# A change to a kernel

A Trainium2 kernel in Tile for eight cores. Each change is traced through the code before it is run; then its result is given, and at the end why.

## The inputs

From the reference program:

~~~python
kernel_name = 'mk_prb_d1_jaxref_r4_f2f730'
~~~

The reference program's inputs, by name, type and shape, before any split over the cores:

~~~text
L0_attn_x: bfloat16 [16, 512, 256]
L0_attn_Wq: bfloat16 [256, 256]
L0_attn_Wk: bfloat16 [256, 256]
L0_attn_Wv: bfloat16 [256, 256]
L0_attn_Wo: bfloat16 [256, 256]
L0_ffn_router_w: bfloat16 [32, 256]
L0_ffn_router_bias: bfloat16 [32]
L0_ffn_gate_w: bfloat16 [32, 128, 256]
L0_ffn_up_w: bfloat16 [32, 128, 256]
L0_ffn_down_w: bfloat16 [32, 256, 128]
L0_ffn_sgate_w: bfloat16 [512, 256]
L0_ffn_sup_w: bfloat16 [512, 256]
L0_ffn_sdown_w: bfloat16 [256, 512]
~~~

## The kernel

This version passes the check below.

~~~python
import math
from contextlib import ExitStack
from concourse import mybir, bass
from concourse.libnrt import ArmIdentity, get_dma_mask_from_physical
BF = mybir.dt.bfloat16
F32 = mybir.dt.float32
I32 = mybir.dt.int32
U32 = mybir.dt.uint32
U16 = mybir.dt.uint16
F16 = mybir.dt.float16
A = mybir.ActivationFunctionType
OP = mybir.AluOpType
AX = mybir.AxisListType
GRP = [list(range(8))]
def input_shard_spec():
    return {"L0_attn_x": (("core_a", "core_b", "hbm"), None, None)}
def kernel(tc, ins, outs):
    nc = tc.nc
    out = outs[0]
    x_d = ins["L0_attn_x"][:, :, :].rearrange("b t d -> (b t) d")
    w_d = {k: ins["L0_" + k] for k in ("attn_Wq", "attn_Wk", "attn_Wv", "attn_Wo", "ffn_router_w", "ffn_router_bias",
                                       "ffn_gate_w", "ffn_up_w", "ffn_down_w", "ffn_sgate_w", "ffn_sup_w", "ffn_sdown_w")}
    with tc.sbuf_pool(name="c", bufs=1) as cp, tc.sbuf_pool(name="w", bufs=2) as wp:
        xt = cp.tile([128, 8, 256], BF, name="xt")
        for b in range(2):
            nc.sync.dma_start(out=xt[:, 4 * b:4 * b + 4, :], in_=x_d[512 * b:512 * b + 512, :].rearrange("(j p) d -> p j d", p=128))
        def load_n(eng, name, src, c, tag=None):
            t = (wp.tile([128, c, src.shape[1]], BF, name=name, tag=tag, bufs=12) if tag else
                 cp.tile([128, c, src.shape[1]], BF, name=name))
            eng.dma_start(out=t[:], in_=src.rearrange("(c p) d -> p c d", p=128))
            return t
        rw = cp.tile([32, 256], BF, name="rw")
        nc.sync.dma_start(out=rw[:], in_=w_d["ffn_router_w"][:, :])
        rb = cp.tile([128, 32], BF, name="rb")
        nc.sync.dma_start(out=rb[:], in_=w_d["ffn_router_bias"][:].partition_broadcast(128))
        wkN = load_n(nc.scalar, "wkN", w_d["attn_Wk"][:, :], 2)
        wqN = load_n(nc.scalar, "wqN", w_d["attn_Wq"][:, :], 2)
        wvN = load_n(nc.scalar, "wvN", w_d["attn_Wv"][:, :], 2)
        dum = cp.tile([128, 1], F32, name="dum")
        nc.vector.memset(dum[:], 0.0)
        nc.scalar.activation(dum[:], dum[:], A.Sin)
        xT = cp.tile([128, 2, 1024], BF, name="xT")
        for c in range(2):
            nc.sync.dma_start_transpose(out=xT[:, c, :], in_=x_d[:, c * 128:(c + 1) * 128])
        gT = cp.tile([128, 2, 4096], BF, name="gT")
        uT = cp.tile([128, 2, 4096], BF, name="uT")
        dT = cp.tile([128, 1, 8192], BF, name="dT")
        g_d = w_d["ffn_gate_w"][:, :, :].rearrange("e h d -> (e h) d")
        u_d = w_d["ffn_up_w"][:, :, :].rearrange("e h d -> (e h) d")
        d_d = w_d["ffn_down_w"][:, :, :].rearrange("e d h -> (e d) h")
        for o in range(4):
            for (t, src) in ((gT, g_d), (uT, u_d)):
                for c in range(2):
                    nc.sync.dma_start_transpose(out=t[:, c, 1024 * o:1024 * o + 1024], in_=src[1024 * o:1024 * o + 1024, c * 128:(c + 1) * 128])
            for c in range(2):
                r = 2048 * o + 1024 * c
                nc.sync.dma_start_transpose(out=dT[:, 0, r:r + 1024], in_=d_d[r:r + 1024, :])
        sgN = load_n(nc.sync, "sgN", w_d["ffn_sgate_w"][:, :], 4, "xg")
        suN = load_n(nc.sync, "suN", w_d["ffn_sup_w"][:, :], 4, "xg")
        sdN = load_n(nc.sync, "sdN", w_d["ffn_sdown_w"][:, :], 2, "xg")
        woN = load_n(nc.sync, "woN", w_d["attn_Wo"][:, :], 2)
        z = cp.tile([128, 128], BF, name="z")
        nc.vector.memset(z[:], 0.0)
        ident = cp.tile([128, 128], BF, name="ident")
        nc.gpsimd.affine_select(out=ident[:], in_=z[:], pattern=[[-1, 128]], compare_op=OP.not_equal, fill=1.0,
                                base=0, channel_multiplier=1)
        pi = cp.tile([128, 2], I32, name="pi")
        nc.gpsimd.iota(pi[:, 0:1], pattern=[[0, 1]], base=0, channel_multiplier=1)
        ti = wp.tile([128, 512], I32, name="ti", tag="y")
        nc.gpsimd.iota(ti[:], pattern=[[1, 512]], base=0, channel_multiplier=0)
        ones = cp.tile([128, 128], BF, name="ones")
        nc.vector.memset(ones[:], 1.0)
        cmask = cp.tile([128, 128], BF, name="cmask")
        nc.gpsimd.affine_select(out=cmask[:], in_=ones[:], pattern=[[1, 128]], compare_op=OP.is_ge, fill=0.0,
                                base=0, channel_multiplier=-1)
        onh = cp.tile([128, 128], F16, name="onh")
        nc.vector.memset(onh[:], 1.0)
        tri = cp.tile([128, 128], F16, name="tri")
        nc.gpsimd.affine_select(out=tri[:], in_=onh[:], pattern=[[1, 128]], compare_op=OP.is_gt, fill=0.0,
                                base=0, channel_multiplier=-1)
        pm = cp.tile([128, 2], I32, name="pm")
        nc.vector.tensor_scalar(out=pm[:, 0:1], in0=pi[:, 0:1], scalar1=7, scalar2=None, op0=OP.bitwise_and)
        nc.vector.tensor_scalar(out=pm[:, 1:2], in0=pi[:, 0:1], scalar1=16, scalar2=None, op0=OP.bitwise_and)
        pf = cp.tile([128, 4], F32, name="pf")
        nc.vector.tensor_scalar(out=pf[:, 0:1], in0=pm[:, 0:1], scalar1=-0.125, scalar2=None, op0=OP.mult)
        nc.vector.tensor_scalar(out=pf[:, 1:2], in0=pm[:, 1:2], scalar1=-0.25 / 16, scalar2=0.25,
                                op0=OP.mult, op1=OP.add)
        nc.vector.memset(pf[:, 2:3], 10000.0)
        ve = cp.tile([128, 8], F32, name="ve")
        mh = cp.tile([128, 4], F32, name="mh")
        nc.vector.memset(mh[:], -0.5)
        nc.gpsimd.tensor_tensor(out=pf[:, 3:4], in0=pf[:, 2:3], in1=pf[:, 0:1], op=OP.pow)
        nc.vector.tensor_scalar(out=pf[:, 3:4], in0=pf[:, 3:4], scalar1=1.0 / (2 * math.pi), scalar2=None, op0=OP.mult)
        ang = wp.tile([128, 512], F32, name="ang", tag="y")
        nc.vector.tensor_scalar(out=ang[:], in0=ti[:], scalar1=pf[:, 3:4], scalar2=pf[:, 1:2], op0=OP.mult, op1=OP.add)
        cs = cp.tile([128, 512], F32, name="cs")
        nc.vector.tensor_scalar(out=cs[:], in0=ang[:], scalar1=12582912.0, scalar2=None, op0=OP.add)
        const_last = nc.vector.scalar_tensor_tensor(out=ang[:], in0=cs[:], scalar=12582912.0, in1=ang[:], op0=OP.subtract, op1=OP.subtract)
        id2i = cp.tile([128, 16], I32, name="id2i")
        nc.gpsimd.iota(id2i[:], pattern=[[256, 4], [0, 4]], base=0, channel_multiplier=2)
        id2 = cp.tile([128, 16], F16, name="id2")
        nc.vector.tensor_copy(out=id2[:], in_=id2i[:])
        iorep = cp.tile([128, 128, 16], F16, name="iorep")
        m16a = cp.tile([128, 8], F16, name="m16a")
        m16 = cp.tile([128, 8], F16, name="m16")
        s16 = cp.tile([128, 8, 16], F16, name="s16")
        s16r = cp.tile([128, 16], F32, name="s16r")
        fold = cp.tile([128, 4, 2, 16], BF, name="fold")
        i4 = ident[:].rearrange("p (a b c) -> p a b c", a=4, b=2)
        foldm = fold[:].rearrange("p a b c -> p (a b c)")
        wqE = cp.tile([128, 2, 512], BF, name="wqE")
        wkE = cp.tile([128, 2, 512], BF, name="wkE")
        wvT = cp.tile([128, 2, 256], BF, name="wvT")
        woT = cp.tile([128, 2, 256], BF, name="woT")
        sgT = cp.tile([128, 2, 512], BF, name="sgT")
        suT = cp.tile([128, 2, 512], BF, name="suT")
        sdT = cp.tile([128, 4, 256], BF, name="sdT")
        rwT = cp.tile([128, 2, 32], BF, name="rwT")
        xn = cp.tile([128, 8, 256], BF, name="xn")
        xnT = cp.tile([128, 2, 512, 2], BF, name="xnT")
        vaug = cp.tile([128, 8, 16, 17], BF, name="vaug")
        res = xn
        acc = cp.tile([128, 8, 256], F32, name="acc")
        st = cp.tile([128, 8, 6], F32, name="st")
        mv = cp.tile([128, 8, 2], F32, name="mv")
        rstd = cp.tile([128, 8], F32, name="rstd")
        nmr = cp.tile([128, 8], F32, name="nmr")
        idx = cp.tile([128, 2, 32, 8], U16, name="idx")
        swr = cp.tile([128, 32], F32, name="swr")
        rbf = cp.tile([128, 32], F32, name="rbf")
        sli = cp.tile([128, 8, 4], I32, name="sli")
        dg = cp.tile([128, 8, 128, 4], BF, name="dg")
        RL = cp.tile([128, 2, 4, 4, 4], F32, name="RL")
        with tc.psum_pool(name="pS", bufs=2) as pS, tc.psum_pool(name="pY", bufs=1) as pY, tc.psum_pool(name="pO", bufs=1) as pO, \
                tc.tile_pool(name="dr", bufs=1, space=bass.MemoryType.DRAM) as dr, ExitStack() as stk:
            gu_cm = ExitStack()
            pM = gu_cm.enter_context(tc.psum_pool(name="pM", bufs=2))
            yd = [dr.tile([4096, 256], BF, name="yd%d" % b) for b in range(2)]
            dve_last = [None]
            rts = {}
            s4s = {}
            pool_last = [None]
            def layernorm(b):
                js = slice(4 * b, 4 * b + 4)
                for j in range(4 * b, 4 * b + 4):
                    nc.vector.bn_stats(out=st[:, j, :], in_=xt[:, j, :])
                    nc.vector.bn_aggr(out=mv[:, j, :], in_=st[:, j, :])
                nc.vector.tensor_scalar(out=ve[:, js], in0=mv[:, js, 1], scalar1=1e-5, scalar2=None, op0=OP.add)
                pool_last[0] = nc.gpsimd.tensor_tensor(out=rstd[:, js], in0=ve[:, js], in1=mh[:, 0:4], op=OP.pow)
                nc.vector.scalar_tensor_tensor(out=nmr[:, js], in0=mv[:, js, 0], scalar=-1.0, in1=rstd[:, js], op0=OP.mult, op1=OP.mult)
            def PP(b):
                return pY
            def TG(b):
                return "y"
            def normalize(b):
                for j in range(4 * b, 4 * b + 4):
                    (nc.gpsimd if b else nc.vector).tensor_scalar(out=xn[:, j, :], in0=xt[:, j, :], scalar1=rstd[:, j:j + 1], scalar2=nmr[:, j:j + 1],
                                            op0=OP.mult, op1=OP.add)
                for kt in range(2):
                    pt = (pY if b else pS).tile([128, 4, 128], BF, name="pt", tag="y" if b else "s")
                    for j in range(4):
                        nc.tensor.transpose(pt[:, j, :], xn[:, 4 * b + j, kt * 128:(kt + 1) * 128], ident[:])
                    if True:
                        nc.scalar.activation(xnT[:, b, :, kt], pt[:].rearrange("p j t -> p (j t)"), A.Copy)
            def load_router():
                pt = pY.tile([128, 2, 32], BF, name="ptr", tag="y")
                for kt in range(2):
                    nc.tensor.transpose(pt[:, kt, :], rw[:, kt * 128:(kt + 1) * 128], ident[0:32, 0:32])
                nc.vector.tensor_copy(out=rwT[:], in_=pt[:])
                ps = pY.tile([128, 32], F32, name="psr", tag="y")
                for kt in range(2):
                    nc.tensor.matmul(ps[:], lhsT=ones[:], rhs=rwT[:, kt, :], start=kt == 0, stop=kt == 1)
                nc.vector.tensor_copy(out=swr[:], in_=ps[:])
                nc.vector.tensor_copy(out=rbf[:], in_=rb[:])
            def wtrans(src, nr, nk, pool, tag):
                pt = pool.tile([128, nk, nr * 128], BF, name="ptw", tag=tag)
                for k in range(nk):
                    for r in range(nr):
                        nc.tensor.transpose(pt[:, k, r * 128:r * 128 + 128], src[:, r, k * 128:k * 128 + 128], ident[:])
                return pt
            def ext(src, dst):
                pt = wtrans(src, 2, 2, pS, "s")
                v = pt[:].rearrange("p k (h i) -> p (k h) i", h=16)
                d = dst[:].rearrange("p k (h i) -> p (k h) i", h=16)
                nc.scalar.activation(d[:, :, 0:16], v[:, :, :], A.Copy)
                nc.scalar.activation(d[:, :, 16:24], v[:, :, 8:16], A.Copy, scale=-1.0)
                nc.scalar.activation(d[:, :, 24:32], v[:, :, 0:8], A.Copy)
            def wcopy(src, dst, nr, nk, pool, tag):
                pt = wtrans(src, nr, nk, pool, tag)
                nc.scalar.activation(dst[:], pt[:], A.Copy)
            def route(b, mid=None):
                js = slice(4 * b, 4 * b + 4)
                def bj(t):
                    return t.unsqueeze(1).to_broadcast([128, 4, 32])
                def be(t):
                    return t.unsqueeze(2).to_broadcast([128, 4, 32])
                pr = PP(b).tile([128, 4, 32], F32, name="pr", tag=TG(b))
                for j in range(4):
                    for kt in range(2):
                        nc.tensor.matmul(pr[:, j, :], lhsT=xT[:, kt, (4 * b + j) * 128:(4 * b + j + 1) * 128], rhs=rwT[:, kt, :],
                                         start=kt == 0, stop=kt == 1)
                t1 = wp.tile([128, 4, 32], F32, name="t1")
                lg = wp.tile([128, 4, 32], F32, name="lg")
                nc.vector.tensor_tensor(out=t1[:], in0=bj(swr[:]), in1=be(nmr[:, js]), op=OP.mult)
                nc.vector.tensor_tensor(out=t1[:], in0=t1[:], in1=bj(rbf[:]), op=OP.add)
                nc.vector.tensor_tensor(out=lg[:], in0=pr[:], in1=be(rstd[:, js]), op=OP.mult)
                nc.vector.tensor_tensor(out=lg[:], in0=lg[:], in1=t1[:], op=OP.add)
                mx = wp.tile([128, 4], F32, name="mx")
                nc.vector.tensor_reduce(out=mx[:], in_=lg[:], axis=AX.X, op=OP.max)
                lgl = nc.vector.tensor_tensor(out=lg[:], in0=lg[:], in1=be(mx[:]), op=OP.subtract)
                ex = wp.tile([128, 4, 32], F32, name="ex")
                nc.scalar.activation(ex[:], lg[:], A.Exp)
                if mid is not None:
                    with tc.issue_after(lgl.ins):
                        mid()
                v8 = wp.tile([128, 4, 8], F32, name="v8")
                i8x = wp.tile([128, 4, 8], U32, name="i8x")
                for j in range(4):
                    nc.vector.max(out=v8[:, j, :], in_=ex[:, j, :])
                for j in range(4):
                    nc.vector.max_index(out=i8x[:, j, :], in_max=v8[:, j, :], in_values=ex[:, j, :])
                ek = wp.tile([128, 4, 4], F16, name="ek")
                nc.vector.tensor_copy(out=ek[:], in_=i8x[:, :, 0:4])
                ohe = wp.tile([128, 32, 16], F16, name="ohe")
                nc.vector.tensor_tensor(out=ohe[:], in0=iorep[:, 0:32, :],
                                        in1=ek[:].rearrange("p j k -> p (j k)").unsqueeze(1).to_broadcast([128, 32, 16]), op=OP.is_equal)
                mk2 = wp.tile([128, 32, 4, 2], F16, name="mk2")
                o4 = ohe[:].rearrange("p e (j k) -> p e j k", j=4)
                nc.vector.tensor_tensor(out=mk2[:], in0=o4[:, :, :, 0:2], in1=o4[:, :, :, 2:4], op=OP.add)
                msk = wp.tile([128, 32, 4], F16, name="msk")
                nc.vector.tensor_tensor(out=msk[:], in0=mk2[:, :, :, 0], in1=mk2[:, :, :, 1], op=OP.add)
                prk = PP(b).tile([128, 4, 32], F32, name="prk", tag=TG(b))
                for jj in range(4):
                    for j2 in range(jj + 1):
                        nc.tensor.matmul(prk[:, jj, :], lhsT=tri[:] if j2 == jj else onh[:], rhs=msk[:, :, j2],
                                         start=j2 == 0, stop=j2 == jj)
                ohid = wp.tile([128, 32, 16], F16, name="ohid")
                nc.vector.tensor_tensor(out=ohid[:], in0=ohe[:], in1=id2[:].unsqueeze(1).to_broadcast([128, 32, 16]), op=OP.mult)
                rk1 = wp.tile([128, 32, 4, 4], F16, name="rk1")
                nc.vector.tensor_tensor(out=rk1[:], in0=ohe[:].rearrange("p e (j k) -> p e j k", j=4),
                                        in1=prk[:].rearrange("p j e -> p e j").unsqueeze(3).to_broadcast([128, 32, 4, 4]), op=OP.mult)
                rk = wp.tile([128, 16], F32, name="rk")
                nc.vector.tensor_reduce(out=rk[:], in_=rk1[:].rearrange("p e j k -> p (j k) e"), axis=AX.X, op=OP.add)
                rkh = wp.tile([128, 16], F16, name="rkh")
                nc.vector.tensor_copy(out=rkh[:], in_=rk[:])
                ohc = wp.tile([128, 128, 16], F16, name="ohc", tag="hs")
                nc.vector.tensor_tensor(out=ohc[:], in0=iorep[:], in1=rkh[:].unsqueeze(1).to_broadcast([128, 128, 16]), op=OP.is_equal)
                plt = PP(b).tile([128, 32], F32, name="plt", tag=TG(b))
                for jk in range(16):
                    nc.tensor.matmul(plt[:], lhsT=ohc[:, :, jk], rhs=ohid[:, :, jk], start=jk == 0, stop=jk == 15)
                lm = wp.tile([128, 8, 32], F16, name="lm")
                nc.vector.tensor_tensor(out=lm[:], in0=plt[:].unsqueeze(1).to_broadcast([128, 8, 32]),
                                        in1=m16[:].unsqueeze(2).to_broadcast([128, 8, 32]), op=OP.mult)
                pix = PP(b).tile([128, 8, 32], F32, name="pix", tag=TG(b))
                nc.tensor.matmul(pix[:].rearrange("p a e -> p (a e)"), lhsT=s16[:].rearrange("p a c -> p (a c)"),
                                 rhs=lm[:].rearrange("p a e -> p (a e)"), start=True, stop=True)
                dve_last[0] = nc.vector.tensor_copy(out=idx[:, b].rearrange("p e a -> p a e"), in_=pix[:])
                sl = wp.tile([128, 16], F32, name="sl")
                nc.vector.scalar_tensor_tensor(out=sl[:], in0=ek[:].rearrange("p j k -> p (j k)"), scalar=128.0, in1=rk[:], op0=OP.mult, op1=OP.add)
                nc.vector.tensor_scalar(out=sli[:, js, :], in0=sl[:].rearrange("p (j k) -> p j k", j=4), scalar1=4095.0, scalar2=None, op0=OP.min)
                rts[b] = (ex, v8, msk, rk)
                return ex, v8, ek, rk
            def route_tail(b, ex, v8, ek, rk):
                js = slice(4 * b, 4 * b + 4)
                zz = wp.tile([128, 4], F32, name="zz")
                nc.vector.tensor_reduce(out=zz[:], in_=ex[:], axis=AX.X, op=OP.add)
                s4 = wp.tile([128, 4], F32, name="s4")
                nc.vector.tensor_reduce(out=s4[:], in_=v8[:, :, 0:4], axis=AX.X, op=OP.add)
                nc.vector.scalar_tensor_tensor(out=s4[:], in0=zz[:], scalar=1e-12, in1=s4[:], op0=OP.mult, op1=OP.max)
                nc.vector.reciprocal(out=s4[:], in_=s4[:])
                s4s[b] = s4
                wk = wp.tile([128, 4, 4], BF, name="wk")
                nc.vector.tensor_tensor(out=wk[:], in0=v8[:, :, 0:4], in1=s4[:].unsqueeze(2).to_broadcast([128, 4, 4]), op=OP.mult)
                for j in range(4):
                    nc.vector.tensor_tensor(out=dg[:, 4 * b + j], in0=idrep[:], in1=wk[:, j, :].unsqueeze(1).to_broadcast([128, 128, 4]), op=OP.mult)
            def vproj(b):
                pv = pS.tile([128, 4, 256], F32, name="pv", tag="s")
                for j in range(4):
                    for kt in range(2):
                        nc.tensor.matmul(pv[:, j, :], lhsT=xnT[:, b, j * 128:j * 128 + 128, kt],
                                         rhs=wvT[:, kt, :], start=kt == 0, stop=kt == 1)
                nc.scalar.activation(vaug[:, 4 * b:4 * b + 4, :, 0:16], pv[:].rearrange("p j (h i) -> p j h i", h=16), A.Copy)
            act_last = [None]
            cnt = [0]
            def swiglu(o, p, n):
                th = wp.tile([128, 256], BF, name="th", bufs=3)
                act_last[0] = nc.scalar.activation(th[:, 0:n], p[:, 0, 0:n], A.Silu)
                nc.vector.tensor_tensor(out=o, in0=th[:, 0:n], in1=p[:, 1, 0:n], op=OP.mult)
            def moe_group(b, q):
                xg = wp.tile([128, 512, 2], BF, name="xg", bufs=12)
                nc.gpsimd.indirect_copy(xg[:], xnT[:, b], idx[:, b, 4 * q:4 * q + 4, :].rearrange("p e a -> p (e a)"),
                                        i_know_this_is_slow=True)
                y = wp.tile([128, 4, 256], BF, name="y")
                py = pS.tile([128, 4, 256], F32, name="py", tag="s")
                for e2 in range(2):
                    p = pM.tile([128, 2, 256], F32, name="gu", tag="gu")
                    for (s, w) in ((0, gT), (1, uT)):
                        for ee in range(2):
                            e4 = 2 * e2 + ee
                            e = 4 * q + e4
                            for kt in range(2):
                                nc.tensor.matmul(p[:, s, ee * 128:ee * 128 + 128], lhsT=w[:, kt, e * 128:e * 128 + 128],
                                                 rhs=xg[:, e4 * 128:e4 * 128 + 128, kt], start=kt == 0, stop=kt == 1)
                    hh = wp.tile([128, 256], BF, name="hh", bufs=3)
                    swiglu(hh[:], p, 256)
                    for ee in range(2):
                        e = 4 * q + 2 * e2 + ee
                        nc.tensor.matmul(py[:, 2 * e2 + ee, :], lhsT=hh[:, ee * 128:ee * 128 + 128], rhs=dT[:, 0, e * 256:e * 256 + 256],
                                         start=True, stop=True)
                    if e2 == 0:
                        nc.scalar.activation(y[:, 0:2, :], py[:, 0:2, :], A.Copy)
                    else:
                        nc.vector.tensor_copy(out=y[:, 2:4, :], in_=py[:, 2:4, :])
                nc.sync.dma_start(out=yd[b][512 * q:512 * q + 512, :].rearrange("(e c) d -> c e d", e=4), in_=y[:])
            qs, ks = {}, {}
            def qk(b, g, src=None):
                gs = slice(g * 128, (g + 1) * 128) if isinstance(g, int) else bass.ds(g * 128, 128)
                if b == 0 and src is None:
                    pk = pM.tile([128, 512], F32, name="pk", tag="gu")[:]
                    pq = pM.tile([128, 512], F32, name="pq", tag="gu")[:]
                else:
                    p = pS.tile([128, 2, 512], F32, name="pqk", tag="s")
                    pk, pq = p[:, 0, :], p[:, 1, :]
                for (p, w) in ((pk, wkE), (pq, wqE)):
                    for kt in range(2):
                        nc.tensor.matmul(p, lhsT=w[:, kt, gs], rhs=xnT[:, b, :, kt] if src is None else src[:, :, kt], start=kt == 0, stop=kt == 1)
                kc = wp.tile([128, 512], BF, name="kc")
                qs[b, str(g)] = wp.tile([128, 512], BF, name="qs", tag="qs" if src is None else "xg", bufs=4 if src is None else 12)
                ks[b, str(g)] = wp.tile([128, 512], BF, name="ks", tag="ks" if src is None else "xg", bufs=4 if src is None else 12)
                nc.vector.tensor_tensor(out=kc[:], in0=pk, in1=cs[:], op=OP.mult)
                nc.vector.tensor_tensor(out=qs[b, str(g)][:], in0=pq, in1=cs[:], op=OP.mult)
                p2 = pO.tile([128, 512], F32, name="pk2", tag="o")
                nc.tensor.matmul(p2[:], lhsT=foldm, rhs=kc[:], start=True, stop=True)
                nc.scalar.activation(ks[b, str(g)][:], p2[:], A.Copy)
                return qs[b, str(g)], ks[b, str(g)]
            def attn_group(b, g):
                k_, q_ = ks[b, str(g)], qs[b, str(g)]
                E = wp.tile([128, 4, 1280], BF, name="E")
                eo = [0, 512, 1024, 896]
                def score(dst, h, j):
                    nc.tensor.matmul(dst, lhsT=k_[32 * h:32 * h + 32, 128 * j:128 * j + 128],
                                     rhs=q_[32 * h:32 * h + 32, 128 * j:512], start=True, stop=True)
                for js, n in (((0,), 512), ((1, 3), 512), ((2,), 256)):
                    for hp in range(2):
                        cnt[0] += 1
                        if b and cnt[0] % 3 == 2:
                            ps = p3.tile([128, 2, 512], F32, name="ps", tag="s3")
                        else:
                            ps = pS.tile([128, 2, 512], F32, name="ps", tag="s")
                        o = 0
                        for j in js:
                            for h2 in range(2):
                                score(ps[:, h2, o:o + 512 - 128 * j], 2 * hp + h2, j)
                            o += 512 - 128 * j
                        act_last[0] = nc.scalar.activation(E[:, 2 * hp:2 * hp + 2, eo[js[0]]:eo[js[0]] + n], ps[:, :, 0:n], A.Exp, scale=0.25)
                for j in range(4):
                    nc.vector.tensor_tensor(out=E[:, :, eo[j]:eo[j] + 128], in0=E[:, :, eo[j]:eo[j] + 128],
                                            in1=cmask[:].unsqueeze(1).to_broadcast([128, 4, 128]), op=OP.mult)
                po = pO.tile([128, 4, 4, 17], F32, name="po", tag="o")
                for i in range(4):
                    for h in range(4):
                        for j in range(i + 1):
                            c0 = eo[j] + 128 * (i - j)
                            nc.tensor.matmul(po[:, i, h, :], lhsT=E[:, h, c0:c0 + 128],
                                             rhs=vaug[:, 4 * b + j, 4 * g + h, :], start=j == 0, stop=j == i)
                rl = RL[:, b, g]
                nc.vector.reciprocal(out=rl, in_=po[:, :, :, 16])
                nc.vector.tensor_tensor(out=osb[:, b, :, 4 * g:4 * g + 4, :], in0=po[:, :, :, 0:16],
                                        in1=rl.unsqueeze(3).to_broadcast([128, 4, 4, 16]), op=OP.mult)
            def shared(b):
                hs = wp.tile([128, 4, 512], BF, name="hs")
                for c in range(4):
                    for h in range(2):
                        p = pM.tile([128, 2, 256], F32, name="gu", tag="gu")
                        for (s, w) in ((0, sgT), (1, suT)):
                            for kt in range(2):
                                nc.tensor.matmul(p[:, s, :], lhsT=w[:, kt, c * 128:c * 128 + 128],
                                                 rhs=xnT[:, b, h * 256:h * 256 + 256, kt], start=kt == 0, stop=kt == 1)
                        swiglu(hs[:, c, h * 256:h * 256 + 256], p, 256)
                return hs
            def base(b, hs, yks=None, tiles=range(4)):
                for i in tiles:
                    pc = pY.tile([128, 256], F32, name="pc", tag="y")
                    ts = slice(i * 128, i * 128 + 128)
                    mm = [(hs[:, c, ts], sdT[:, c, :]) for c in range(4)]
                    if yks is not None:
                        mm += [(dg[:, 4 * b + i, :, k], yks[i][:, k, :]) for k in range(4)]
                    for n, (l, r) in enumerate(mm):
                        nc.tensor.matmul(pc[:], lhsT=l, rhs=r, start=n == 0, stop=n == len(mm) - 1)
                    nc.vector.tensor_tensor(out=acc[:, 4 * b + i, :], in0=pc[:], in1=xt[:, 4 * b + i, :], op=OP.add)
            def final(b):
                oT = wp.tile([128, 2, 512], BF, name="oT", bufs=1)
                for kt in range(2):
                    pt = pO.tile([128, 4, 128], BF, name="pt", tag="o")
                    for i in range(4):
                        nc.tensor.transpose(pt[:, i, :], osb[:, b, i, 8 * kt:8 * kt + 8, :], ident[:])
                    nc.vector.tensor_copy(out=oT[:, kt, :], in_=pt[:].rearrange("p j t -> p (j t)"))
                for i in range(0, 4, 2):
                    pf2 = (pY if i else pO).tile([128, 2, 256], F32, name="pf2", tag="y" if i else "o")
                    for ii in range(2):
                        ts = slice((i + ii) * 128, (i + ii) * 128 + 128)
                        for kt in range(2):
                            nc.tensor.matmul(pf2[:, ii, :], lhsT=oT[:, kt, ts], rhs=woT[:, kt, :], start=kt == 0, stop=kt == 1)
                    nc.vector.tensor_tensor(out=res[:, 4 * b + i:4 * b + i + 2, :], in0=pf2[:], in1=acc[:, 4 * b + i:4 * b + i + 2, :], op=OP.add)
            def guard(b):
                ck = wp.tile([128, 80], F32, name="ck")
                rl = RL[:, b].rearrange("p g i h -> p (g i h)")
                nc.vector.tensor_scalar(out=ck[:, 64:80], in0=rts[b][3][:], scalar1=127.5, scalar2=None, op0=OP.is_lt)
                nc.vector.tensor_scalar(out=ck[:, 0:64], in0=rl, scalar1=1e-25, scalar2=None, op0=OP.is_ge)
                nc.vector.scalar_tensor_tensor(out=ck[:, 0:64], in0=rl, scalar=1e25, in1=ck[:, 0:64], op0=OP.is_le, op1=OP.mult)
                cn = wp.tile([128, 1], F32, name="cn")
                nc.vector.tensor_reduce(out=cn[:], in_=ck[:], axis=AX.X, op=OP.add)
                cb = wp.tile([128, 1], BF, name="cb")
                nc.vector.tensor_copy(out=cb[:], in_=cn[:])
                pg = pY.tile([1, 1], F32, name="pg", tag="y")
                nc.tensor.matmul(pg[:], lhsT=cb[:], rhs=ones[:, 0:1], start=True, stop=True)
                ci = wp.tile([1, 1], I32, name="ci")
                nc.vector.tensor_scalar(out=ci[:], in0=pg[:], scalar1=10239.5, scalar2=None, op0=OP.is_ge)
                return nc.values_load(ci[:], min_val=0, max_val=1)
            def fallback(b, hs):
                wd = wp.tile([128, 4, 32], F32, name="wd", bufs=1)
                ex, v8, msk, rk = rts[b]
                nc.vector.tensor_tensor(out=wd[:], in0=ex[:], in1=msk[:].rearrange("p e j -> p j e"), op=OP.mult)
                nc.vector.tensor_tensor(out=wd[:], in0=wd[:], in1=s4s[b][:].unsqueeze(2).to_broadcast([128, 4, 32]), op=OP.mult)
                base(b, hs)
                kio = wp.tile([128, 512], I32, name="kio", tag="y")
                nc.gpsimd.iota(kio[:], pattern=[[1, 512]], base=0, channel_multiplier=0)
                kif = wp.tile([128, 512], F32, name="kif", tag="y")
                nc.vector.tensor_copy(out=kif[:], in_=kio[:])
                thi = wp.tile([128, 4], I32, name="thi", bufs=1)
                nc.gpsimd.iota(thi[:], pattern=[[128, 4]], base=0, channel_multiplier=1)
                thr = wp.tile([128, 4], F32, name="thr", bufs=1)
                nc.vector.tensor_copy(out=thr[:], in_=thi[:])
                with tc.For_i(0, 4) as g:
                    q_, k_ = qk(b, g, xnT[:, b])
                    vg = wp.tile([128, 4, 4, 17], BF, name="vg", tag="th", bufs=3)
                    nc.vector.tensor_copy(out=vg[:], in_=vaug[:, 4 * b:4 * b + 4, bass.ds(g * 4, 4), :])
                    with tc.For_i(0, 4) as i:
                        neg = wp.tile([128, 512], F32, name="neg", tag="E")
                        nc.vector.tensor_scalar(out=neg[:], in0=kif[:], scalar1=thr[:, bass.ds(i, 1)], scalar2=-1e30, op0=OP.is_gt, op1=OP.mult)
                        qi = wp.tile([128, 128], BF, name="qi", tag="th", bufs=3)
                        nc.vector.tensor_copy(out=qi[:], in_=q_[:, bass.ds(i * 128, 128)])
                        og = wp.tile([128, 4, 16], BF, name="og", tag="th", bufs=3)
                        for h in range(4):
                            hs = slice(32 * h, 32 * h + 32)
                            ps = pS.tile([128, 512], F32, name="ps", tag="s")
                            nc.tensor.matmul(ps[:], lhsT=qi[hs, :], rhs=k_[hs, :], start=True, stop=True)
                            sm = wp.tile([128, 512], F32, name="sm", tag="E")
                            nc.vector.tensor_tensor(out=sm[:], in0=ps[:], in1=neg[:], op=OP.add)
                            mx = wp.tile([128, 1], F32, name="amx")
                            nc.vector.tensor_reduce(out=mx[:], in_=sm[:], axis=AX.X, op=OP.max)
                            nm = wp.tile([128, 1], F32, name="anm")
                            nc.gpsimd.tensor_scalar(out=nm[:], in0=mx[:], scalar1=-0.25, scalar2=None, op0=OP.mult)
                            P = wp.tile([128, 512], BF, name="P", tag="hh", bufs=3)
                            nc.scalar.activation(P[:], sm[:], A.Exp, bias=nm[:], scale=0.25)
                            pt = pY.tile([128, 4, 128], BF, name="pt", tag="y")
                            for j in range(4):
                                nc.tensor.transpose(pt[:, j, :], P[:, 128 * j:128 * j + 128], ident[:])
                            PT = wp.tile([128, 4, 128], BF, name="PT", tag="hh", bufs=3)
                            nc.scalar.activation(PT[:], pt[:], A.Copy)
                            po = pO.tile([128, 17], F32, name="po", tag="o")
                            for j in range(4):
                                nc.tensor.matmul(po[:], lhsT=PT[:, j, :], rhs=vg[:, j, h, :], start=j == 0, stop=j == 3)
                            rl = wp.tile([128, 1], F32, name="arl")
                            nc.vector.reciprocal(out=rl[:], in_=po[:, 16:17])
                            nc.scalar.activation(og[:, h, :], po[:, 0:16], A.Copy, scale=rl[:])
                        nc.vector.tensor_copy(out=osb[:, b, bass.ds(i, 1), bass.ds(g * 4, 4), :].rearrange("p i h d -> p (i h) d"), in_=og[:])
                with tc.For_i(0, 32) as e:
                    we = wp.tile([128, 4], F32, name="we")
                    nc.vector.tensor_copy(out=we[:], in_=wd[:, :, bass.ds(e, 1)].rearrange("p i e -> p (i e)"))
                    gu = wp.tile([128, 2, 2, 128], BF, name="gue", tag="xg", bufs=12)
                    nc.vector.tensor_copy(out=gu[:, 0], in_=gT[:, :, bass.ds(e * 128, 128)])
                    nc.vector.tensor_copy(out=gu[:, 1], in_=uT[:, :, bass.ds(e * 128, 128)])
                    de = wp.tile([128, 256], BF, name="de", tag="xg", bufs=12)
                    nc.vector.tensor_copy(out=de[:], in_=dT[:, 0, bass.ds(e * 256, 256)])
                    for h in range(2):
                        p = pS.tile([128, 2, 512], F32, name="gu", tag="s")
                        for s in range(2):
                            for kt in range(2):
                                nc.tensor.matmul(p[:, s, 0:256], lhsT=gu[:, s, kt, :],
                                                 rhs=xnT[:, b, h * 256:h * 256 + 256, kt], start=kt == 0, stop=kt == 1)
                        hh = wp.tile([128, 256], BF, name="hh", tag="hh", bufs=3)
                        th = wp.tile([128, 256], BF, name="th", bufs=3)
                        nc.scalar.activation(th[:], p[:, 0, 0:256], A.Tanh, scale=0.5)
                        sg = wp.tile([128, 256], F32, name="sg", tag="E")
                        nc.vector.scalar_tensor_tensor(out=sg[:], in0=th[:], scalar=1.0, in1=p[:, 0, 0:256], op0=OP.add, op1=OP.mult)
                        nc.vector.scalar_tensor_tensor(out=hh[:], in0=sg[:], scalar=0.5, in1=p[:, 1, 0:256], op0=OP.mult, op1=OP.mult)
                        for ii in range(2):
                            i = 2 * h + ii
                            py = pY.tile([128, 256], F32, name="py", tag="y")
                            nc.tensor.matmul(py[:], lhsT=hh[:, 128 * ii:128 * ii + 128], rhs=de[:], start=True, stop=True)
                            ac = acc[:, 4 * b + i, :]
                            nc.vector.scalar_tensor_tensor(out=ac, in0=py[:], scalar=we[:, i:i + 1], in1=ac, op0=OP.mult, op1=OP.add)
                final(b)
            last = [None]
            def gather(b):
                yks = []
                for i in range(4):
                    yk = wp.tile([128, 4, 256], BF, name="yk", tag="xg", bufs=12)
                    yks.append(yk)
                    for k in range(4):
                        last[0] = nc.gpsimd.indirect_dma_start(out=yk[:, k, :], out_offset=None, in_=yd[b][:, :],
                                                               in_offset=bass.IndirectOffsetOnAxis(ap=sli[:, 4 * b + i, k:k + 1], axis=0))
                return yks
            nc.scalar.activation(cs[:], ang[:], A.Sin, scale=-6.2831845)
            nc.vector.tensor_reduce(out=s16r[:], in_=ident[:].rearrange("p (a b) -> p b a", a=8), axis=AX.X, op=OP.add)
            nc.vector.tensor_copy(out=s16[:], in_=s16r[:].unsqueeze(1).to_broadcast([128, 8, 16]))
            for s in range(2):
                const_last = nc.vector.tensor_tensor(out=fold[:, :, s, :], in0=i4[:, :, 0, :], in1=i4[:, :, 1, :], op=OP.add)
            ext(wkN, wkE)
            ext(wqN, wqE)
            with tc.issue_after(const_last.ins):
                layernorm(0)
                load_router()
            rstd0 = pool_last[0]
            normalize(0)
            wcopy(wvN, wvT, 2, 2, pO, "o")
            with tc.issue_after(rstd0.ins):
                nc.gpsimd.memset(vaug[:, :, :, 16], 1.0)
                nc.gpsimd.tensor_copy(out=iorep[:], in_=ti[:, 0:128].unsqueeze(2).to_broadcast([128, 128, 16]))
                idrep = cp.tile([128, 128, 4], BF, name="idrep")
                nc.gpsimd.affine_select(out=m16a[:], in_=onh[:, 0:8], pattern=[[-16, 8]], compare_op=OP.is_ge, fill=0.0,
                                        base=0, channel_multiplier=1)
                nc.gpsimd.affine_select(out=m16[:], in_=m16a[:], pattern=[[16, 8]], compare_op=OP.is_ge, fill=0.0,
                                        base=15, channel_multiplier=-1)
            osb = wp.tile([128, 2, 4, 16, 16], BF, name="osb", bufs=1)
            qk(0, 0)
            vproj(0)
            rt0 = route(0, lambda: layernorm(1))
            idx0 = dve_last[0]
            qk(0, 1)
            attn_group(0, 0)
            with tc.issue_after(idx0.ins):
                rt1 = route(1)
            normalize(1)
            for g in range(1, 4):
                if g < 3:
                    qk(0, g + 1)
                attn_group(0, g)
            with tc.issue_after(act_last[0].ins):
                for q in range(8):
                    moe_group(0, q)
                wcopy(sgN, sgT, 4, 2, pO, "o")
                wcopy(suN, suT, 4, 2, pO, "o")
                wcopy(sdN, sdT, 2, 4, pO, "o")
                wcopy(woN, woT, 2, 2, pO, "o")
                hs0 = shared(0)
                for q in range(8):
                    moe_group(1, q)
                hs1 = shared(1)
            silu_last = act_last[0]
            gu_cm.close()
            p3 = stk.enter_context(tc.psum_pool(name="p3", bufs=1))
            yA = gather(0)
            yB = gather(1)
            tc.hold_ready_signals(GRP, behind=last[0].ins)
            nc.scalar.activation(idrep[:], ident[:].unsqueeze(2).to_broadcast([128, 128, 4]), A.Copy)
            vproj(1)
            qk(1, 0)
            qk(1, 1)
            with tc.issue_after(dve_last[0].ins):
                route_tail(0, *rt0)
                route_tail(1, *rt1)
            qk(1, 2)
            qk(1, 3)
            base(0, hs0, yA)
            final(0)
            PA = {}
            for k in range(128):
                a = ArmIdentity(k, n=128)
                PA[a.logical] = a.pa
            pid = nc.sync.partition_id()
            def send(pieces):
                for arm in tc.SwitchCoreId([mybir.EngineType.Pool]):
                    r = arm.logical % 8
                    t = PA[arm.logical - r]
                    m = get_dma_mask_from_physical(arm.pa.phys, t.phys)
                    for (d, j0, n, sem) in pieces:
                        cc.remote_dma(d[:, r], res[:, j0:j0 + n, :], remote_sem=sem, pid=t.pnc,
                                      routing_id=t.rid, dma_engine_mask=m)
                    if r == 0:
                        tot = 0
                        for s in range(8):
                            tot += bin(get_dma_mask_from_physical(PA[arm.logical + s].phys, t.phys)).count("1")
                        for (d, j0, n, sem) in pieces:
                            cc.wait_inc(sem, tot, acquire=[d])
                with tc.If(pid == 0):
                    for (d, j0, n, sem) in pieces:
                        bb, j1 = j0 // 4, j0 % 4
                        nc.sync.dma_start(out=out[:, :, :].rearrange("(r b) t d -> b r (t d)", b=2)[bb, :, 32768 * j1:32768 * (j1 + n)].rearrange("r (a f) -> r a f", a=8),
                                          in_=obuf[bb, :, j1:j1 + n].rearrange("r j p d -> r (j p d)").rearrange("r (a f) -> r a f", a=8))
            obuf = nc.dram_tensor("obuf", [2, 8, 4, 128, 256], BF)
            dA, dB = [obuf[b].rearrange("r j p d -> p r j d") for b in range(2)]
            with tc.collective(replica_groups=GRP, shared_outs=[obuf[:, :, :, :, :]], sems=3) as cc:
                for g in range(4):
                    with tc.issue_after(silu_last.ins):
                        attn_group(1, g)
                    if g == 0:
                        ok = guard(0)
                        with tc.If(ok < 1, preferred_fallthrough_block=False):
                            fallback(0, hs0)
                        send([(dA, 0, 4, cc.sems[0])])
                    if g in (1, 2):
                        base(1, hs1, yB, (2 * g - 2, 2 * g - 1))
                ok = guard(1)
                final(1)
                with tc.If(ok < 1, preferred_fallthrough_block=False):
                    fallback(1, hs1)
                send([(dB[:, :, 0:2], 4, 2, cc.sems[1]), (dB[:, :, 2:4], 6, 2, cc.sems[2])])
~~~

## The check

Each version is built for the chip and then run in the instruction-level simulator with its race detector on. The run must end, and the outputs must be finite and agree with the reference within bounds. A version can fail by a data race, a semaphore race, a deadlock, NaN or inf, wrong values, a read of memory that it has not written, or a refusal by the build. The simulator fills memory that was never written with NaN and refuses most reads of bytes that still belong to an earlier tile. Tile gives a tile its slot at its first write; tiles of one tag take their slots in the order in which the code first writes them, while other ready work may be reordered; a deadlock over slots is found when the kernel is built.

## Change 1, to the kernel above

~~~diff
--- before.py
+++ after.py
@@ -333,10 +333,11 @@
                 nc.tensor.matmul(p2[:], lhsT=foldm, rhs=kc[:], start=True, stop=True)
                 nc.scalar.activation(ks[b, str(g)][:], p2[:], A.Copy)
                 return qs[b, str(g)], ks[b, str(g)]
-            def attn_group(b, g):
+            Es = {}
+            eo = [0, 512, 1024, 896]
+            def scores(b, g):
                 k_, q_ = ks[b, str(g)], qs[b, str(g)]
-                E = wp.tile([128, 4, 1280], BF, name="E")
-                eo = [0, 512, 1024, 896]
+                E = Es[b, g] = wp.tile([128, 4, 1280], BF, name="E")
                 def score(dst, h, j):
                     nc.tensor.matmul(dst, lhsT=k_[32 * h:32 * h + 32, 128 * j:128 * j + 128],
                                      rhs=q_[32 * h:32 * h + 32, 128 * j:512], start=True, stop=True)
@@ -356,6 +357,8 @@
                 for j in range(4):
                     nc.vector.tensor_tensor(out=E[:, :, eo[j]:eo[j] + 128], in0=E[:, :, eo[j]:eo[j] + 128],
                                             in1=cmask[:].unsqueeze(1).to_broadcast([128, 4, 128]), op=OP.mult)
+            def pv_group(b, g):
+                E = Es[b, g]
                 po = pO.tile([128, 4, 4, 17], F32, name="po", tag="o")
                 for i in range(4):
                     for h in range(4):
@@ -388,13 +391,16 @@
                     for n, (l, r) in enumerate(mm):
                         nc.tensor.matmul(pc[:], lhsT=l, rhs=r, start=n == 0, stop=n == len(mm) - 1)
                     nc.vector.tensor_tensor(out=acc[:, 4 * b + i, :], in0=pc[:], in1=xt[:, 4 * b + i, :], op=OP.add)
-            def final(b):
-                oT = wp.tile([128, 2, 512], BF, name="oT", bufs=1)
-                for kt in range(2):
-                    pt = pO.tile([128, 4, 128], BF, name="pt", tag="o")
-                    for i in range(4):
-                        nc.tensor.transpose(pt[:, i, :], osb[:, b, i, 8 * kt:8 * kt + 8, :], ident[:])
-                    nc.vector.tensor_copy(out=oT[:, kt, :], in_=pt[:].rearrange("p j t -> p (j t)"))
+            oTs = {}
+            def out_t(b, kt):
+                if kt == 0:
+                    oTs[b] = wp.tile([128, 2, 512], BF, name="oT", bufs=1)
+                pt = pO.tile([128, 4, 128], BF, name="pt", tag="o")
+                for i in range(4):
+                    nc.tensor.transpose(pt[:, i, :], osb[:, b, i, 8 * kt:8 * kt + 8, :], ident[:])
+                nc.vector.tensor_copy(out=oTs[b][:, kt, :], in_=pt[:].rearrange("p j t -> p (j t)"))
+            def proj(b):
+                oT = oTs[b]
                 for i in range(0, 4, 2):
                     pf2 = (pY if i else pO).tile([128, 2, 256], F32, name="pf2", tag="y" if i else "o")
                     for ii in range(2):
@@ -402,6 +408,10 @@
                         for kt in range(2):
                             nc.tensor.matmul(pf2[:, ii, :], lhsT=oT[:, kt, ts], rhs=woT[:, kt, :], start=kt == 0, stop=kt == 1)
                     nc.vector.tensor_tensor(out=res[:, 4 * b + i:4 * b + i + 2, :], in0=pf2[:], in1=acc[:, 4 * b + i:4 * b + i + 2, :], op=OP.add)
+            def final(b):
+                out_t(b, 0)
+                out_t(b, 1)
+                proj(b)
             def guard(b):
                 ck = wp.tile([128, 80], F32, name="ck")
                 rl = RL[:, b].rearrange("p g i h -> p (g i h)")
@@ -423,9 +433,9 @@
                 nc.vector.tensor_tensor(out=wd[:], in0=ex[:], in1=msk[:].rearrange("p e j -> p j e"), op=OP.mult)
                 nc.vector.tensor_tensor(out=wd[:], in0=wd[:], in1=s4s[b][:].unsqueeze(2).to_broadcast([128, 4, 32]), op=OP.mult)
                 base(b, hs)
-                kio = wp.tile([128, 512], I32, name="kio", tag="y")
+                kio = wp.tile([128, 512], I32, name="kio", tag="xg", bufs=12)
                 nc.gpsimd.iota(kio[:], pattern=[[1, 512]], base=0, channel_multiplier=0)
-                kif = wp.tile([128, 512], F32, name="kif", tag="y")
+                kif = wp.tile([128, 512], F32, name="kif", tag="xg", bufs=12)
                 nc.vector.tensor_copy(out=kif[:], in_=kio[:])
                 thi = wp.tile([128, 4], I32, name="thi", bufs=1)
                 nc.gpsimd.iota(thi[:], pattern=[[128, 4]], base=0, channel_multiplier=1)
@@ -436,7 +446,7 @@
                     vg = wp.tile([128, 4, 4, 17], BF, name="vg", tag="th", bufs=3)
                     nc.vector.tensor_copy(out=vg[:], in_=vaug[:, 4 * b:4 * b + 4, bass.ds(g * 4, 4), :])
                     with tc.For_i(0, 4) as i:
-                        neg = wp.tile([128, 512], F32, name="neg", tag="E")
+                        neg = wp.tile([128, 512], F32, name="neg", tag="xg", bufs=12)
                         nc.vector.tensor_scalar(out=neg[:], in0=kif[:], scalar1=thr[:, bass.ds(i, 1)], scalar2=-1e30, op0=OP.is_gt, op1=OP.mult)
                         qi = wp.tile([128, 128], BF, name="qi", tag="th", bufs=3)
                         nc.vector.tensor_copy(out=qi[:], in_=q_[:, bass.ds(i * 128, 128)])
@@ -445,7 +455,7 @@
                             hs = slice(32 * h, 32 * h + 32)
                             ps = pS.tile([128, 512], F32, name="ps", tag="s")
                             nc.tensor.matmul(ps[:], lhsT=qi[hs, :], rhs=k_[hs, :], start=True, stop=True)
-                            sm = wp.tile([128, 512], F32, name="sm", tag="E")
+                            sm = wp.tile([128, 512], F32, name="sm", tag="y")
                             nc.vector.tensor_tensor(out=sm[:], in0=ps[:], in1=neg[:], op=OP.add)
                             mx = wp.tile([128, 1], F32, name="amx")
                             nc.vector.tensor_reduce(out=mx[:], in_=sm[:], axis=AX.X, op=OP.max)
@@ -482,7 +492,7 @@
                         hh = wp.tile([128, 256], BF, name="hh", tag="hh", bufs=3)
                         th = wp.tile([128, 256], BF, name="th", bufs=3)
                         nc.scalar.activation(th[:], p[:, 0, 0:256], A.Tanh, scale=0.5)
-                        sg = wp.tile([128, 256], F32, name="sg", tag="E")
+                        sg = wp.tile([128, 256], F32, name="sg", tag="y")
                         nc.vector.scalar_tensor_tensor(out=sg[:], in0=th[:], scalar=1.0, in1=p[:, 0, 0:256], op0=OP.add, op1=OP.mult)
                         nc.vector.scalar_tensor_tensor(out=hh[:], in0=sg[:], scalar=0.5, in1=p[:, 1, 0:256], op0=OP.mult, op1=OP.mult)
                         for ii in range(2):
@@ -529,14 +539,16 @@
             rt0 = route(0, lambda: layernorm(1))
             idx0 = dve_last[0]
             qk(0, 1)
-            attn_group(0, 0)
+            scores(0, 0)
             with tc.issue_after(idx0.ins):
                 rt1 = route(1)
             normalize(1)
             for g in range(1, 4):
                 if g < 3:
                     qk(0, g + 1)
-                attn_group(0, g)
+                scores(0, g)
+                pv_group(0, g - 1)
+            pv_group(0, 3)
             with tc.issue_after(act_last[0].ins):
                 for q in range(8):
                     moe_group(0, q)
@@ -592,18 +604,25 @@
             obuf = nc.dram_tensor("obuf", [2, 8, 4, 128, 256], BF)
             dA, dB = [obuf[b].rearrange("r j p d -> p r j d") for b in range(2)]
             with tc.collective(replica_groups=GRP, shared_outs=[obuf[:, :, :, :, :]], sems=3) as cc:
-                for g in range(4):
-                    with tc.issue_after(silu_last.ins):
-                        attn_group(1, g)
-                    if g == 0:
-                        ok = guard(0)
-                        with tc.If(ok < 1, preferred_fallthrough_block=False):
-                            fallback(0, hs0)
-                        send([(dA, 0, 4, cc.sems[0])])
-                    if g in (1, 2):
-                        base(1, hs1, yB, (2 * g - 2, 2 * g - 1))
+                with tc.issue_after(silu_last.ins):
+                    scores(1, 0)
+                    scores(1, 1)
+                pv_group(1, 0)
+                ok = guard(0)
+                with tc.If(ok < 1, preferred_fallthrough_block=False):
+                    fallback(0, hs0)
+                send([(dA, 0, 4, cc.sems[0])])
+                scores(1, 2)
+                pv_group(1, 1)
+                base(1, hs1, yB, (0, 1))
+                scores(1, 3)
+                pv_group(1, 2)
+                out_t(1, 0)
+                base(1, hs1, yB, (2, 3))
+                pv_group(1, 3)
                 ok = guard(1)
-                final(1)
+                out_t(1, 1)
+                proj(1)
                 with tc.If(ok < 1, preferred_fallthrough_block=False):
                     fallback(1, hs1)
                 send([(dB[:, :, 0:2], 4, 2, cc.sems[1]), (dB[:, :, 2:4], 6, 2, cc.sems[2])])
~~~

### Trace

1. Hunks in order.
   - `attn_group` splits into `scores` (PSUM tags "s"/"s3", tag "E") and `pv_group` (tag "o", `RL`, `osb`); `Es` and `eo` move to the outer scope.
   - `final` splits into `out_t` (`oT`, tag "o") and `proj` (tags "o"/"y", `res`).
   - In `fallback`, `kio`, `kif` and `neg` move to tag "xg", and `sm` and `sg` to tag "y".
   - Batch 0's loop runs `scores(0, g)` before `pv_group(0, g - 1)`.
   - In the collective, `scores(1, 1)` precedes the first If, and `out_t(1, 0)` comes before group 3's `pv_group`.

2. Names. Does `pv_group` find what `attn_group` had? `E = Es[b, g]` is filled by `E = Es[b, g] = wp.tile(...)`, and each pv call follows its scores call. `eo = [0, 512, 1024, 896]` is bound before either is called and not rebound. `score` still closes over `k_` and `q_`. `osb` is bound before the first pv call. All eight pairs are called: (0,0) to (0,3) and (1,0) to (1,3). No call of `attn_group` remains.

3. Tag "E" has two slots (pool `bufs=2`), 4*1280*2 = 10240 bytes each. Batch 0: E(0,0) takes one and E(0,1) the other, then `pv_group(0, 0)` reads the first. At g=2 E(0,2) needs the slot of E(0,0), whose last reader is already traced. At g=3 E(0,3) needs that of E(0,1), read by `pv_group(0, 1)` at g=2. At most two are live. Batch 1: E(1,0), E(1,1), pv 0, E(1,2), pv 1, E(1,3), pv 2, pv 3. Again each third allocation follows the releasing pv.

4. Can tag "o" (one slot) form a cycle with "E"? The order of first writes is pk2(0,0), pk2(0,1), pk2(0,2), po(0,0), pk2(0,3), po(0,1), po(0,2), po(0,3). pk2(0,3) waits for po(0,0) to be read by VectorE. po(0,0) needs E(0,0) and `vaug`, neither of which needs pk2(0,3). `scores(0, 3)` needs pk2(0,3) and the slot freed by pv(0,1). pv(0,1) needs po after pk2(0,3)'s ScalarE copy, which does not need scores(0,3). The graph runs one way. The `wcopy` tiles follow po(0,3).

5. Scores' PSUM. `cnt` rises six per group in the same group order, so the same tiles go to `p3`. `ps` tiles are released by the Exp that reads them, never held until pv, so the extra group in flight adds no PSUM tile. Banks: pS 4, pY 1, pO 1, and p3 takes 2 after pM closes; total 8, unchanged.

6. `act_last[0]` after the batch 0 loop is still the last Exp of `scores(0, 3)`; pv has no ScalarE work. `scores(1, 2)` and `scores(1, 3)` lose `issue_after(silu_last.ins)`. Does that lose a data dependency? That edge only orders issue on ScalarE. The E slots, `qs`, `ks` and PSUM slots are still tracked, and both calls come after the first If. Nothing relied on the edge for data.

7. First If with E(1,1) live. The removed lines `name="neg", tag="E"` and `name="sm", tag="E"` would have needed two E slots while one is held by a tile whose reader comes after the If. In the new text do any fallback tiles use "E"? `neg` is "xg", `sm` and `sg` are "y", and `qk` with `src` uses "kc" and "xg". None remain, so the held slot blocks nothing there.

8. Tag "xg", 12 slots. Entering `fallback(0)`, the four `yB` tiles are live until `base(1, ...)`; `yA` was consumed by `base(0, hs0, yA)`. Inside: `kio`, `kif`, `qs`, `ks`, `neg`, later `gue` and `de`. Seven even if none were released, plus 4 is 11. Counted as a rotation: loads 3, moe 16, gathers 8 make 27, so yB are numbers 24 to 27 and the fallback takes 28 to 34, over numbers 16 to 22, which are moe and `yA` tiles already read. Size: `neg` is 512*4 = 2048 bytes, and `xg` is 512*2*2 = 2048, so no growth. In `fallback(1)` yB is finished.

9. Tag "y", two slots of 2048 bytes. `sm` is 2048 and `sg` 1024. The moe `y` tiles end with their DMA stores, and the later gathers read `yd`. `kio` and `kif` no longer hold "y", so each `sm` needs one slot, is read by the reduction and the Exp, and is released. `neg` and `kif` survive the whole h loop in their own xg slots. Does rotating `sm` ever hit `neg`? Different tags, so no.

10. `out_t(1, 0)` reads `osb[:, 1, i, 0:8]`, heads 0 to 7, which are groups 0 and 1. `pv_group(1, 0)` and `pv_group(1, 1)` are traced earlier. `out_t(1, 1)` reads heads 8 to 15, after `pv_group(1, 2)` and `pv_group(1, 3)`. Each `pt` in tag "o" is transposed into and copied out before the next "o" tile, po(1,3) included. No unwritten read.

11. `oT`, one slot. `final(0)` and the conditional `final(0)` both finish with `proj(0)` before `out_t(1, 0)`. The tile of batch 1 lives until `proj(1)`, traced before the second If. `fallback(1)` calls `final(1)`, where `out_t(1, 0)` makes a new tile and replaces `oTs[1]`; the old one has no later reader. A live oT across the first If would be a cycle, but it is created after it.

12. `proj(1)` reads `acc` tiles 4 to 7; `base(1, hs1, yB, (0, 1))` and `(2, 3)` both precede it. `pg` and `pc` share the single pY slot in sequence, each read by VectorE. `res` tiles 4 to 7 are disjoint from the batch 0 send, `res[:, 0:4, :]`. `guard(1)` reads `RL[:, 1]` after all four groups wrote it; `guard(0)` reads batch 0's. Sends and semaphore counts are unchanged.

13. New engine pairs: moving pv later means TensorE writes po while ScalarE reads other tiles' banks. The Trainium skill on PSUM says two engines in one bank and quadrant collide; here po has its own bank in pO and Tile orders accesses to it.

14. Weighing: no fault found. The riskiest new access is E(1,1) held over the first If, closed by the retagging `name="sm", tag="y"` and `name="neg", tag="xg"`; next is `oT`, closed by its position after that If. The forecast is that the version passes.

Verdict before the run: it passes the check (chance of passing: 88 in 100).

### Result

The version passed the check.

## Why change 1 passed

A near version deadlocked:

~~~text
concourse.bass_interp.DeadlockException: Deadlock detected!
Tile ps_2889 (needed by I-2890, InstMatmult from kernel.py::342) is waiting for a slot of tag 's3' of pool 'p3' (bufs=1); all of that tag's slots are held by ps_2873.
Tile neg_2105 (needed by I-2030, BassTileConditionalBlock from kernel.py::612) is waiting for a slot of tag 'E' of pool 'w' (bufs=2); only 1 of that tag's slots is held (by E_1928), but this control-flow block can't start until as many are free as its body uses.
If the tiles on a line above must be live at the same time, raise bufs= for their tag or give some of them another tag.
[cut]
~~~

From that version to this one:

~~~diff
--- before.py
+++ after.py
@@ -434,7 +434,7 @@
                 nc.vector.tensor_tensor(out=wd[:], in0=wd[:], in1=s4s[b][:].unsqueeze(2).to_broadcast([128, 4, 32]), op=OP.mult)
                 base(b, hs)
-                kio = wp.tile([128, 512], I32, name="kio", tag="y")
+                kio = wp.tile([128, 512], I32, name="kio", tag="xg", bufs=12)
                 nc.gpsimd.iota(kio[:], pattern=[[1, 512]], base=0, channel_multiplier=0)
-                kif = wp.tile([128, 512], F32, name="kif", tag="y")
+                kif = wp.tile([128, 512], F32, name="kif", tag="xg", bufs=12)
                 nc.vector.tensor_copy(out=kif[:], in_=kio[:])
                 thi = wp.tile([128, 4], I32, name="thi", bufs=1)
@@ -447,5 +447,5 @@
                     nc.vector.tensor_copy(out=vg[:], in_=vaug[:, 4 * b:4 * b + 4, bass.ds(g * 4, 4), :])
                     with tc.For_i(0, 4) as i:
-                        neg = wp.tile([128, 512], F32, name="neg", tag="E")
+                        neg = wp.tile([128, 512], F32, name="neg", tag="xg", bufs=12)
                         nc.vector.tensor_scalar(out=neg[:], in0=kif[:], scalar1=thr[:, bass.ds(i, 1)], scalar2=-1e30, op0=OP.is_gt, op1=OP.mult)
                         qi = wp.tile([128, 128], BF, name="qi", tag="th", bufs=3)
@@ -456,5 +456,5 @@
                             ps = pS.tile([128, 512], F32, name="ps", tag="s")
                             nc.tensor.matmul(ps[:], lhsT=qi[hs, :], rhs=k_[hs, :], start=True, stop=True)
-                            sm = wp.tile([128, 512], F32, name="sm", tag="E")
+                            sm = wp.tile([128, 512], F32, name="sm", tag="y")
                             nc.vector.tensor_tensor(out=sm[:], in0=ps[:], in1=neg[:], op=OP.add)
                             mx = wp.tile([128, 1], F32, name="amx")
@@ -493,5 +493,5 @@
                         th = wp.tile([128, 256], BF, name="th", bufs=3)
                         nc.scalar.activation(th[:], p[:, 0, 0:256], A.Tanh, scale=0.5)
-                        sg = wp.tile([128, 256], F32, name="sg", tag="E")
+                        sg = wp.tile([128, 256], F32, name="sg", tag="y")
                         nc.vector.scalar_tensor_tensor(out=sg[:], in0=th[:], scalar=1.0, in1=p[:, 0, 0:256], op0=OP.add, op1=OP.mult)
                         nc.vector.scalar_tensor_tensor(out=hh[:], in0=sg[:], scalar=0.5, in1=p[:, 1, 0:256], op0=OP.mult, op1=OP.mult)
~~~

The risky place is the first If of the collective. `scores(1, 1)` is now traced before `guard(0)`, while `pv_group(1, 1)`, its only later reader, comes after that If. So one of the two "E" slots is held across the conditional block. The message gives the rule that decides: a control-flow block "can't start until as many are free as its body uses".

In the near version `neg` and `sm` stood in tag "E" together, with `sm` written while `neg` must survive the h loop, so the body needed both slots. The message names `neg_2105`, "only 1 of that tag's slots is held (by E_1928)"; likely that is the tile of `scores(1, 1)`. The `p3` line, where `ps_2889` waits on `ps_2873`, is likely a knock-on of the same stall.

In this version `name="neg", tag="xg", bufs=12` and `name="sm", tag="y"`, with `sg` also in "y", leave no "E" tile in the body. Moving `kio` and `kif` to "xg" frees "y": `kif` must live through the loops, beside which `sm` would share two slots. The four `yB` tiles hold "xg" across the If, which leaves eight of twelve for the body. In the kernel before the change, `pv_group`'s work ended inside `attn_group(1, 0)` before the If, so no "E" tile was live there.

On a chip. No chip run of this version is shown, and a pass in the simulator leaves that open.

The trace in hindsight. The forecast was right. Step 7 decided it: it found E(1,1) held over the If and the retagging that removes "E" from the body; step 8's count of four `yB` plus seven body tiles, 11 of 12, closes the new tag. Step 8's sizes recount as 2048 bytes each. Step 12's "`pg` and `pc` share the single pY slot in sequence, each read by VectorE" holds. Step 4 is false in one point: "The `wcopy` tiles follow po(0,3)" overlooks `wcopy(wvN, wvT, 2, 2, pO, "o")`, which the code places before `qk(0, 0)`, so its tile is first in this part of tag "o"; ScalarE copies it out before pk2(0,0), and no cycle arises from it. The pass settles the doubts on "E", "xg" and "y" at build time; the fallback bodies' values are not shown to have been run.

To carry over. When work is moved so that a tile stays live across a Tile If, add that tile to the slots which the block's body needs of the same tag, and repeat the sum for every tag to which body tiles are moved.
